# A change to a kernel

A Trainium2 kernel in raw Bass. Each change is traced through the code before it is run; then its result is given, and at the end why.

## The inputs

From the reference program:

~~~python
kernel_name = 'mk_hybrid_d2_jaxref_r8_7d5246'
~~~

The reference program's inputs, by name, type and shape:

~~~text
L0_attn_a_x: float32 [1, 1024, 256]
L0_attn_a_Wq: float32 [256, 256]
L0_attn_a_Wk: float32 [256, 256]
L0_attn_a_Wv: float32 [256, 256]
L0_attn_a_Wo: float32 [256, 256]
L0_attn_b_w_in: float32 [1024, 256]
L0_attn_b_w_out: float32 [256, 512]
L0_attn_b_conv_w: float32 [512, 1, 4]
L0_attn_b_conv_b: float32 [512]
L0_attn_b_D: float32 [512]
L0_ffn_w12: float32 [8, 256, 256]
L0_ffn_w3: float32 [8, 256, 128]
L0_ffn_router_w: float32 [8, 256]
L0_ffn_expert_bias: float32 [8]
L0_ffn_sw1: float32 [1024, 256]
L0_ffn_sw2: float32 [1024, 256]
L0_ffn_sw3: float32 [256, 1024]
L1_attn_a_A_log: float32 [256, 16]
L1_attn_a_D: float32 [256]
L1_attn_a_x_proj_w: float32 [160, 256]
L1_attn_a_dt_proj_w: float32 [256, 128]
L1_attn_a_dt_proj_b: float32 [256]
L1_attn_b_Wq: float32 [256, 4096]
L1_attn_b_Wk: float32 [256, 512]
L1_attn_b_Wv: float32 [256, 512]
L1_attn_b_Wo: float32 [4096, 256]
L1_attn_b_q_norm_w: float32 [128]
L1_attn_b_k_norm_w: float32 [128]
L1_ffn_gate_w: float32 [16, 256]
L1_ffn_wg: float32 [16, 256, 128]
L1_ffn_wu: float32 [16, 256, 128]
L1_ffn_wd: float32 [16, 128, 256]
~~~

## The kernel

This version passes the check below. Parts that the changes do not touch are left out, as marked.

~~~python
from contextlib import ExitStack
import concourse.bass as bass
from concourse import mybir
F32 = mybir.dt.float32
F32R = mybir.dt.float32r
BF16 = mybir.dt.bfloat16
U32 = mybir.dt.uint32
I32 = mybir.dt.int32
ALU = mybir.AluOpType
ACT = mybir.ActivationFunctionType
AX = mybir.AxisListType.X
P = 128
T, D = 1024, 256
NT = T // P
DC = D // P
HALF = 512
# ... lines 17 to 22 stand in the diff
        self.eng, self.sem, self.n = eng, sem, 0
    def then(self, ins):
        self.n += 1
        ins.then_inc(self.sem, 1)
        self.eng.wait_ge(self.sem, self.n)
class Sems:
    def __init__(self, nc, tag):
        self.nc, self.tag, self.all = nc, tag, []
    def __enter__(self):
        return self
    def __call__(self, name):
        self.all.append(self.nc.alloc_semaphore(f"{self.tag}_{name}"))
# ... lines 35 to 38 left out
class Core:
    def __init__(self, nc, ctx):
        def sb(name, shape, dt=F32):
            return ctx.enter_context(nc.sbuf_tensor(name, shape, dt))
        self.nc = nc
        self.x = sb("stream", [P, NT, D])
        self.xnT = sb("xnT", [P, DC, T])
        self.xnT_high = sb("xnT_high", [P, DC, T], F32R)
        self.xnT_low = sb("xnT_low", [P, DC, T], F32R)
        self.ident = sb("ident", [P, P])
        self.zeros = sb("zeros", [P, HALF], BF16)
        self.minus_half = sb("minus_half", [P, NT])
        self.acc = ctx.enter_context(nc.psum_tensor("acc", [P, 4, HALF], F32))
        self.aux = ctx.enter_context(nc.psum_tensor("aux", [P, 4, HALF], F32))
def start(i):
    return isinstance(i, int) and i == 0
def pipeline(eng, steps, stages, body, done=0, lead=None):
# ... lines 56 to 69 left out
def three(w_high, w_low, x_high, x_low):
    return ((w_high, x_high), (w_high, x_low), (w_low, x_high))
def constants(nc, core, x_dram):
    with ExitStack() as ctx:
        sem = ctx.enter_context(Sems(nc, "start"))
        x_in = sem("x_in")
        filled = sem("filled")
# ... lines 77 to 82 left out
        def _(pool):
            pool.memset(core.ident[:, :], 0.0).then_inc(filled, 1)
            pool.wait_ge(filled, 1)
            pool.affine_select(out=core.ident[:, :], in_=core.ident[:, :], compare_op=ALU.not_equal,
                               fill=1.0, base=0, pattern=[[-1, P]], channel_multiplier=1)
# ... lines 88 to 94 stand in the diff
        self.whole = whole
# ... lines 96 to 102 stand in the diff
        self.rstd_ready = sem("rstd_ready")
        self.xn_ready = sem("xn_ready")
        self.turned = sem("turned")
        self.xnT_ready = sem("xnT_ready")
        self.high_ready = sem("xnT_high_ready")
        self.low_ready = sem("xnT_low_ready")
    def vector(self, dve):
        c = self.core
        def statistics(q):
            for t in (2 * q, 2 * q + 1):
                dve.bn_stats(self.stats[:, t, :], c.x[:, t, :]).then_inc(self.stats_done, 1)
            for t in (2 * q, 2 * q + 1):
                dve.wait_ge(self.stats_done, t + 1)
                dve.bn_aggr(self.mv[:, t, :], self.stats[:, t, :]).then_inc(self.var_ready, 1)
# ... lines 117 to 123 stand in the diff
            pair = slice(2 * q * P, (2 * q + 2) * P)
            dve.tensor_tensor(c.xnT_low[:, :, pair], c.acc[:, q, :].rearrange("p (k t) -> p k t", k=DC),
                              c.xnT_high[:, :, pair].bitcast(F32), ALU.subtract).then_inc(self.low_ready, 1)
# ... lines 127 to 133 left out
    def gpsimd(self, pool):
        for q in range(NT // 2):
            two = slice(2 * q, 2 * q + 2)
            pool.wait_ge(self.var_ready, 2 * q + 2)
            pool.tensor_scalar(self.rstd[:, two], self.mv[:, two, 1], LN_EPS, None, ALU.add).then_inc(self.eps_added, 1)
# ... lines 139 to 150 left out
    def scalar(self, act):
        c = self.core
        for q in range(NT // 2):
            act.wait_ge(self.turned, q + 1)
            act.activation(c.xnT_high[:, :, 2 * q * P:(2 * q + 2) * P],
                           c.acc[:, q, :].rearrange("p (k t) -> p k t", k=DC), ACT.Copy).then_inc(self.high_ready, 1)
        for q in range(NT // 2 if self.whole else 0):
            act.wait_ge(self.low_ready, q + 1)
            act.activation(c.xnT[:, :, 2 * q * P:(2 * q + 2) * P],
                           c.acc[:, q, :].rearrange("p (k t) -> p k t", k=DC),
                           ACT.Copy).then_inc(self.xnT_ready, 1)
def ffn_layer(nc, core, tag, up_dram, down_dram, router_dram, bias_dram, slots_dram, y_dram, shared):
    routed = E - shared
    UP = DC * 2 * P
    SLOTS, HIDDEN = 4, 4
    STAGES = 6
# ... lines 167 to 177 stand in the diff
        steps = []
        def dense(i):
            steps.extend(("split", m) for m in splits.get(i, ()))
            steps.extend([("up", i), ("silu", i)])
            if i == 3:
                steps.extend([("round", 0), ("round", 1), ("round", 2)])
            elif i > 3 and i != FRONT:
# ... lines 185 to 194 stand in the diff
            if shared and s == 0:
# ... lines 196 to 211 stand in the diff
            sparse(s)
        dense(FRONT)
        sparse(TILES + 3)
# ... lines 215 to 228 stand in the diff
        if shared:
            w_high = sb("w_high", [P, SLOTS, UP + D], F32R)
            w_low = sb("w_low", [P, SLOTS, UP + D], F32R)
            silu_g = sb("silu_g", [P, 2, HALF])
            hidden = sb("hidden", [P, HIDDEN, HALF])
# ... lines 234 to 241 stand in the diff
        rank = sb("rank", [P, NT, routed])
        falling = sb("falling", [P, NT, routed])
        best = sb("best", [P, 2, NT, routed])
# ... lines 245 to 252 left out
        upto = sb("upto", [P, routed + 1])
        one_each = sb("one_each", [P, routed + 1])
        spot = sb("spot", [P, NT, routed])
# ... lines 256 to 274 stand in the diff
        shifted = sem("shifted")
        exp_ready = sem("exp_ready")
        mask_ready = sem("mask_ready")
# ... lines 278 to 287 stand in the diff
        w_low_by_pool = sem("w_low_by_pool")
        g_ready = sem("g_ready")
        u_ready = sem("u_ready")
# ... lines 291 to 293 left out
        low_ready = sem("low_ready")
        down_done = sem("down_done")
        xs_turned = sem("xs_turned")
# ... lines 297 to 301 left out
        y_ready = sem("y_ready")
        small = sem("small")
        added = sem("added")
        acc, aux = core.acc, core.aux
        def part_cols(s):
            return slice(0 if s < TILES else D, D + P if s >= 3 else D)
        def w_split(m):
            e = LOADS[m]
# ... lines 310 to 316 stand in the diff
        @block.sync
        def _(sp):
            sp.dma_start(w_router[:, :, :], router_dram).then_inc(router_in, 16)
            if bias_dram is not None:
                sp.dma_start(bias[:, :], bias_dram.rearrange("(a e) -> a e", a=1).to_broadcast([P, routed])).then_inc(router_in, 16)
            for m, e in enumerate(LOADS):
                if m >= STAGES:
                    sp.wait_ge(w_low_by_pool if by_pool[m - STAGES] else w_low_ready, low_count(m - STAGES))
                sp.dma_start(w[:, m % STAGES, 0:UP], up_dram[e:e + 1].rearrange("a p k n -> (a p) (k n)")).then_inc(w_in[m % STAGES], 16)
                sp.dma_start(w[:, m % STAGES, UP:], down_dram[e:e + 1].rearrange("a p n -> (a p) n")).then_inc(w_in[m % STAGES], 16)
            def load(s):
                sp.dma_start(xs[:, s % RING, :], slots_dram[s * P:(s + 1) * P, :]).then_inc(tile_in[s % RING], 16)
# ... lines 329 to 347 stand in the diff
            pool.memset(mask[:, NT:NT + 1, :], 0.0).then_inc(set_up, 1)
            pool.memset(one_each[:, :], 1.0).then_inc(set_up, 1)
            pool.memset(tiles[:, 0:1], 0.0).then_inc(set_up, 1)
            pool.iota(limits[:, :], [[P, LIMITS]], base=0, channel_multiplier=0,
# ... lines 352 to 358 stand in the diff
                if by_pool[m]:
                    split_high, split_low = w_split(m)
                    pool.wait_ge(w_high_ready, m + 1)
# ... lines 362 to 378 stand in the diff
                act.wait_ge(w_in[m % STAGES], 32 * (m // STAGES) + 32)
                if SLOTS <= LOADS[m] < shared:
                    act.wait_ge(down_done, 2 * (LOADS[m] - SLOTS) + 2)
                act.activation(w_split(m)[0], w[:, m % STAGES, :], ACT.Copy).then_inc(w_high_ready, 1)
            def silu(n):
                act.wait_ge(g_ready, n + 1)
                if n >= 2:
# ... lines 386 to 405 stand in the diff
                elif kind == "silu":
                    silu(n)
                elif kind == "share" and not shared:
                    act.wait_ge(shifted, 1)
                    act.activation(probs[:, :, :], select[:, :, :], ACT.Exp).then_inc(exp_ready, 1)
                elif kind == "round":
# ... lines 412 to 414 left out
                    act.activation(high[:, n % SLOTS], hidden[:, n % HIDDEN], ACT.Copy).then_inc(high_ready, 1)
                elif kind == "part":
                    cols = part_cols(n)
                    act.wait_ge(xs_turned, n + 1)
                    if n >= 3:
                        act.wait_ge(risen, n - 2)
                    act.activation(part_high[:, n % 3, cols], aux[:, n % 2, cols], ACT.Copy).then_inc(part_high_ready, 1)
                elif kind == "gate":
                    act.wait_ge(risen, n)
                    if n >= 4:
# ... lines 425 to 427 left out
                        act.activation(y_tile[:, m % 4, :], aux[:, 2 + n % 2, D:2 * D], ACT.Copy).then_inc(y_ready, 1)
# ... lines 429 to 433 left out
        def _(dve):
            def split(m):
                if not by_pool[m]:
                    split_high, split_low = w_split(m)
                    dve.wait_ge(w_high_ready, m + 1)
                    dve.tensor_tensor(split_low, w[:, m % STAGES, :], split_high.bitcast(F32),
                                      ALU.subtract).then_inc(w_low_ready, 1)
            def hide(n):
                dve.wait_ge(silu_ready, n + 1)
                dve.wait_ge(u_ready, n + 1)
                if n >= HIDDEN:
                    dve.wait_ge(low_ready, n - HIDDEN + 1)
# ... lines 446 to 456 stand in the diff
            def over(stat_ap):
                return stat_ap.unsqueeze(2).to_broadcast(wide)
            if shared:
                dve.wait_ge(exp_ready, 1)
                s.then(dve.tensor_scalar(select[:], select[:], 1.0, None, ALU.add))
                s.then(dve.reciprocal(probs[:], select[:]))
# ... lines 463 to 469 stand in the diff
                s.then(dve.tensor_tensor(rank[:], key, over((stat if j else top)[:]), ALU.is_equal))
                s.then(dve.tensor_tensor(rank[:], rank[:], falling[:], ALU.mult))
                s.then(dve.tensor_reduce(stat[:], rank[:], AX, ALU.max))
                s.then(dve.tensor_tensor(best[:, j], rank[:], over(stat[:]), ALU.is_equal))
# ... lines 474 to 484 stand in the diff
            dve.wait_ge(ranked, 1)
            few = [P, routed, LIMITS]
            s.then(dve.tensor_tensor(over_limit[:], count.unsqueeze(2).to_broadcast(few),
                                     limits[:].unsqueeze(1).to_broadcast(few), ALU.is_gt))
            s.then(dve.tensor_reduce(tiles[:, 1:], over_limit[:], AX, ALU.add))
            s.then(dve.tensor_tensor_scan(upto[:], one_each[:], tiles[:], 0.0, ALU.mult, ALU.add))
            s.then(dve.scalar_tensor_tensor(spot[:], upto[:, 0:routed].unsqueeze(1).to_broadcast(wide), float(P), before,
# ... lines 492 to 503 stand in the diff
                    s.then(dve.reciprocal(stat[:], stat[:]))
                    s.then(dve.tensor_tensor(probs[:], probs[:], over(stat[:]), ALU.mult))
                dve.wait_ge(index_ready, 1)
                s.then(dve.tensor_tensor(pick[:], best[:], probs[:].unsqueeze(1).to_broadcast(both), ALU.mult))
                s.then(dve.tensor_reduce(share[:], pick[:], AX, ALU.add))
                s.then(dve.tensor_tensor(stat[:], share[:, 0, :], share[:, 1, :], ALU.add))
# ... lines 510 to 515 stand in the diff
                elif kind == "hide":
                    hide(n)
                elif kind == "share":
                    shares()
                elif kind == "round":
                    dve.wait_ge(high_ready, n + 1)
                    dve.tensor_tensor(low[:, n % SLOTS], hidden[:, n % HIDDEN], high[:, n % SLOTS].bitcast(F32),
                                      ALU.subtract).then_inc(low_ready, 1)
                elif kind == "part":
                    cols = part_cols(n)
# ... lines 526 to 531 stand in the diff
                        dve.wait_ge(xs_turned, n)
                    dve.tensor_tensor(s_hidden[:, (n - 1) % 3, :], s_silu[:, n % 2, :], aux[:, 2 + n % 2, P:2 * P],
                                      ALU.mult).then_inc(s_hidden_ready, 1)
# ... lines 535 to 542 stand in the diff
                    dve.tensor_tensor(core.x[:, 2 * q:2 * q + 2, :], core.x[:, 2 * q:2 * q + 2, :],
                                      acc[:, q, :].rearrange("p (t d) -> p t d", t=2), ALU.add).then_inc(added, 1)
        @block.tensor
        def _(pe):
            expert = {}
            def choose():
                if len(expert) < TILES:
                    s = len(expert)
                    expert[s] = pe.value_load(tile_expert[0:1, s:s + 1], min_val=0, max_val=routed - 1)
            def up(n):
# ... lines 553 to 563 stand in the diff
                        pe.wait_ge(part_low_ready, TILES + 2 + g)
                    if n == FRONT + 1:
                        pe.wait_ge(y_ready, TILES - 1 + (1 - g))
                    for k in range(DC):
                        cols = slice(k * 2 * P + g * P, k * 2 * P + (g + 1) * P)
                        tokens = slice(n % 2 * HALF, (n % 2 + 1) * HALF)
# ... lines 570 to 579 stand in the diff
                pe.wait_ge(low_ready, n + 1)
                for t in range(NT // 2):
                    tile = n % 2 * (NT // 2) + t
# ... lines 583 to 587 left out
            def turn(s):
                if shared and s == 0:
                    pe.wait_ge(silu_ready, FRONT - 1)
                elif shared and s == 1:
                    pe.wait_ge(hidden_ready, FRONT - 1)
                elif s >= 2:
                    pe.wait_ge(part_low_ready, s - 1)
                if s < TILES:
                    pe.wait_ge(tile_in[s % RING], 16 * (s // RING) + 16)
# ... lines 597 to 601 left out
                last.then_inc(xs_turned, 1)
# ... lines 603 to 605 left out
            def rise(s):
                if s == 1:
# ... lines 608 to 620 stand in the diff
                    pe.wait_ge(y_ready, s - 5)
                pe.wait_ge(part_low_ready, s)
                r = (s - 1) % 3
                if s - 1 < TILES:
                    for k in range(DC):
                        rows = slice(k * P, (k + 1) * P)
# ... lines 627 to 629 left out
                if s >= 4:
                    for m, (a, b) in enumerate(three(part_high[:, r, D:], part_low[:, r, D:],
                                                     *sparse_weights(s - 4, slice(UP, UP + D)))):
                        last = pe.matmul(aux[:, 2 + s % 2, D:2 * D], a, b, start=m == 0, stop=m == 2)
# ... lines 634 to 647 stand in the diff
                up(1)
            pe.wait_ge(mask_ready, 1)
            pe.matmul(acc[:, 1, 0:(NT + 1) * routed], earlier[:, :], mask[:, :, :].rearrange("p t e -> p (t e)"),
# ... lines 651 to 656 left out
            if not shared:
                pe.wait_ge(experts_ready, 1)
# ... lines 659 to 665 stand in the diff
            for kind, n in steps:
                if kind == "up":
# ... lines 668 to 681 left out
def gqa_layer(nc, core, wq_dram, wkv_dram, wo_dram, norm_w_dram, cos_dram, sin_dram):
    with ExitStack() as ctx:
        def sb(name, shape, dt=F32):
            return ctx.enter_context(nc.sbuf_tensor(f"gqa_{name}", shape, dt))
        sem = ctx.enter_context(Sems(nc, "gqa"))
        norm = Norm(nc, core, ctx, sem, "gqa", whole=False)
# ... lines 688 to 765 left out
        acc, aux = core.acc, core.aux
# ... lines 767 to 771 left out
        def width(j):
# ... lines 773 to 777 left out
        def upto(value, total):
# ... lines 779 to 825 left out
        def _(pool):
# ... lines 827 to 831 left out
            pool.affine_select(out=below[:, :], in_=below[:, :], compare_op=ALU.is_ge, fill=-BIG,
                               base=0, pattern=[[-1, P]], channel_multiplier=1).then_inc(made, 1)
# ... lines 834 to 863 left out
        def _(act):
# ... lines 865 to 881 left out
            def split(i, j):
                if j % NT == 0:
                    h = 4 * i + j // NT
                    s = j // NT % 2
                    act.wait_ge(w_q_in[s], 16 * (2 * i + j // (2 * NT)) + 16)
                    if not (start(i) and j < 2 * NT):
                        act.wait_ge(projected, 2 * h - 2)
                    act.activation(w_q_high[:, s, :], w_q[:, s, :], ACT.Copy).then_inc(w_q_high_ready, 1)
# ... lines 890 to 1007 left out
            def split(i, j):
                if j % NT == 0:
                    s = j // NT % 2
                    dve.wait_ge(w_q_high_ready, 4 * i + j // NT + 1)
                    dve.tensor_tensor(w_q_low[:, s, :], w_q[:, s, :], w_q_high[:, s, :].bitcast(F32), ALU.subtract).then_inc(w_q_low_ready, 1)
# ... lines 1013 to 1153 left out
STACK = 3 * HD0
UNITS = 12
def masked_attention_layer(nc, core, wq_dram, wk_dram, wv_dram, wo_dram, slots_dram):
    SCALE = 1.0 / T ** 0.5
    HALVES = (0, 2, 1, 3)
    LOADS = 6
    LAG = 6
    RING = 6
# ... lines 1162 to 1167 left out
        steps, units = [], PAIRS * UNITS
# ... lines 1169 to 1193 left out
    steps = order()
    def places():
        place, before, had, left = {}, {}, [None] * 3, [0.0] * 3
        pe = dve = act = 0.0
        for kind, n in steps:
# ... lines 1199 to 1221 left out
    with ExitStack() as ctx:
        def sb(name, shape, dt=F32):
            return ctx.enter_context(nc.sbuf_tensor(f"mat_{name}", shape, dt))
        sem = ctx.enter_context(Sems(nc, "mat"))
        norm = Norm(nc, core, ctx, sem, "mat", whole=False)
# ... lines 1227 to 1231 left out
        after = sb("after", [P, P])
# ... lines 1233 to 1255 left out
        ring = [core.xnT[:, 0, :], core.xnT[:, 1, :]]
# ... lines 1257 to 1264 left out
        w_low_ready = sem("w_low_ready")
        wo_in = sem("wo_in")
        ones_in = sem("ones_in")
        cleared = sem("cleared")
# ... lines 1269 to 1276 left out
        low_ready = sem("low_ready")
# ... lines 1278 to 1306 left out
        acc, aux = core.acc, core.aux
        slots = [acc[:, 0:2, :], acc[:, 2:4, :], aux[:, 0:2, :]]
        place, before = places()
# ... lines 1310 to 1321 left out
        def _(sp):
# ... lines 1323 to 1326 left out
            for g in range(2):
                sp.dma_start(qk[64 * g + STACK:64 * g + STACK + 1, :, 1, :].bitcast(F32),
                             outT_head[0:1, :].unsqueeze(1).to_broadcast([1, PAIRS, T])).then_inc(ones_in, 16)
            def rows(p, side, r):
                return [qk[64 * g + r * HD0:64 * g + (r + 1) * HD0, p, side, :].bitcast(F32) for g in range(2)]
            def stack(p):
                sp.wait_ge(low_ready, 2 if p < PAIRS // 2 else 4)
                half = p // 4
                for side, parts in ((0, (high, high, low)), (1, (high, low, high))):
                    for r, part in enumerate(parts):
                        for g in range(2):
                            a = (2 * (p % 4) + g) * HD0
                            sp.dma_start(rows(p, side, r)[g], part[a:a + HD0, 2 * side + half, :].bitcast(F32)).then_inc(qk_in[p], 16)
            for p in range(3):
                stack(p)
            for p in range(PAIRS):
                sp.wait_ge(row_ready, p + 1)
                for g in range(2):
                    sp.dma_start(qk[64 * g + STACK:64 * g + STACK + 1, p, 0, :].rearrange("a (t q) -> a t q", t=NT).bitcast(F32),
                                 row[g * NT:(g + 1) * NT, p % 2, :].bitcast(F32)).then_inc(row_in[p % 2], 16)
# ... lines 1347 to 1354 stand in the diff
            pool.memset(outT_head[0:1, :], 1.0).then_inc(made, 1)
            norm.gpsimd(pool)
# ... lines 1357 to 1362 left out
            pool.iota(masked_keys[:, :], [[-P, NT]], base=T - 1, channel_multiplier=-1,
                      allow_small_or_imprecise_dtypes=True).then_inc(made, 1)
            pool.memset(v_now[:, :, :, HD0:HD0 + 1], 1.0).then_inc(made, 1)
            pool.wait_ge(made, 9)
            for g in range(2):
                rows = slice(64 * g, 64 * g + 64)
                pool.affine_select(out=pick[rows], in_=pick[rows], compare_op=ALU.not_equal, fill=1.0,
                                   base=0, pattern=[[64, 2], [-1, P]], channel_multiplier=1).then_inc(made, 1)
                pool.wait_ge(made, 10 + 3 * g)
                pool.affine_select(out=below[rows], in_=below[rows], compare_op=ALU.is_ge, fill=-BIG,
                                   base=0, pattern=[[64, 2], [-1, P]], channel_multiplier=1).then_inc(made, 1)
                pool.wait_ge(made, 11 + 3 * g)
                pool.affine_select(out=below_k[rows], in_=below_k[rows], compare_op=ALU.is_ge, fill=-BIG,
                                   base=0, pattern=[[-64, 2], [1, P]], channel_multiplier=-1).then_inc(made, 1)
                pool.wait_ge(made, 12 + 3 * g)
            pool.affine_select(out=top[:, :], in_=top[:, :], compare_op=ALU.not_equal, fill=BIG,
                               base=-(T - 1), pattern=[[P, NT]], channel_multiplier=1).then_inc(made, 1)
            pool.affine_select(out=after[:, :], in_=after[:, :], compare_op=ALU.is_ge, fill=1.0,
                               base=0, pattern=[[1, P]], channel_multiplier=-1).then_inc(made, 1)
# ... lines 1382 to 1515 left out
        def _(pe):
# ... lines 1517 to 1519 left out
            for n, m in enumerate(HALVES):
                if n >= 2:
                    pe.wait_ge(low_ready, n - 1)
                for h in range(2):
                    for k in range(DC):
                        cols = slice(m * P, (m + 1) * P)
                        tokens = slice(h * HALF, (h + 1) * HALF)
# ... lines 1527 to 1530 left out
            for t in range(NT):
                for k in range(DC):
                    tokens = slice(t * P, (t + 1) * P)
# ... lines 1534 to 1557 left out
            def add_mask(s, at, mask):
                for j in range(2):
                    for g in range(2):
                        rows = slice(64 * g, 64 * g + 64)
                        last = pe.matmul(s[:, g, at:at + P], pick[rows, j, :], mask[rows, j, :], start=False, stop=j == 1)
                return last
            def query(n):
# ... lines 1565 to 1570 left out
                for g in range(2):
                    rows = slice(64 * g, 64 * g + STACK)
# ... lines 1573 to 1680 left out
def conv_layer(nc, core, in_dram, out_dram, channel_dram):
    with ExitStack() as ctx:
        def sb(name, shape, dt=F32):
            return ctx.enter_context(nc.sbuf_tensor(f"conv_{name}", shape, dt))
        sem = ctx.enter_context(Sems(nc, "conv"))
        norm = Norm(nc, core, ctx, sem, "conv", whole=False)
# ... lines 1687 to 1700 left out
        w_low_ready = sem("w_low_ready")
# ... lines 1702 to 1711 left out
        acc, aux = core.acc, core.aux
# ... lines 1713 to 1776 left out
        def _(pe):
# ... lines 1778 to 1782 left out
            for f in range(NC + 2):
                if f < NC:
                    pe.wait_ge(w_low_ready, f + 1)
                    for w, done, read in ((0, xi_done, xi_ready), (1, gate_done, gate_ready)):
                        if f >= 1:
                            pe.wait_ge(read, f)
                        for h in range(2):
                            for k in range(DC):
                                tokens = slice(h * HALF, (h + 1) * HALF)
# ... lines 1792 to 1803 left out
def scan_layer(nc, core, in_dram, bc_dram, dt_dram, channel_dram, a_log_dram):
    with ExitStack() as ctx:
        def sb(name, shape, dt=F32):
            return ctx.enter_context(nc.sbuf_tensor(f"scan_{name}", shape, dt))
        sem = ctx.enter_context(Sems(nc, "scan"))
        norm = Norm(nc, core, ctx, sem, "scan")
# ... lines 1810 to 1833 left out
        low_ready = sem("low_ready")
        bc_done = sem("bc_done")
        split = sem("split")
# ... lines 1837 to 1852 left out
        y_ready = sem("y_ready")
        y_turned = sem("y_turned")
        added = sem("added")
        acc, aux = core.acc, core.aux
# ... lines 1857 to 1972 left out
        def _(pe):
# ... lines 1974 to 2013 left out
            for q in range(NT // 2):
                pe.wait_ge(y_ready, DC)
# ... lines 2016 to 2020 left out
def store(nc, core, out_dram):
    with ExitStack() as ctx:
        stored = ctx.enter_context(nc.semaphore("stored"))
        block = ctx.enter_context(nc.Block())
        @block.sync
        def _(sp):
# ... lines 2027 to 2034 stand in the diff
        masked_attention_layer(nc, core, a["a0_wq"], a["a0_wk"], a["a0_wv"], a["a0_wo"], slots_dram)
        ffn_layer(nc, core, "f1", a["f0_up"], a["f0_down"], a["f0_router"], a["f0_bias"], slots_dram, y_dram, 8)
# ... lines 2037 to 2043 left out
def layouts(inputs):
    import numpy as np
    i = {k: np.asarray(v) for k, v in inputs.items()}
    def rows(w):
# ... lines 2048 to 2097 left out
~~~

## The check

Each version is built for the chip and then run in the instruction-level simulator with its race detector on. The run must end, and the outputs must be finite and agree with the reference within bounds. A version can fail by a data race, a semaphore race, a deadlock, NaN or inf, wrong values, a read of memory that it has not written, or a refusal by the build. The simulator fills memory that was never written with NaN and refuses most reads of bytes that still belong to an earlier tile.

## Change 1, to the kernel above

~~~diff
--- before.py
+++ after.py
@@ -17,6 +17,7 @@
 LN_EPS = 1e-5
 E = 16
 FFN_TILES = 2 * NT + E - 1
+ROW = D + 16
 BIG = 1e30
 class Steps:
     def __init__(self, eng, sem):
@@ -88,7 +89,7 @@
             pool.memset(core.zeros[:, :], 0.0)
             pool.memset(core.minus_half[:, :], -0.5)
 class Norm:
-    def __init__(self, nc, core, ctx, sem, tag, whole=True):
+    def __init__(self, nc, core, ctx, sem, tag, whole=True, width=D):
         def sb(name, shape, dt=F32):
             return ctx.enter_context(nc.sbuf_tensor(f"{tag}_{name}", shape, dt))
         self.core = core
@@ -96,7 +97,7 @@
         self.stats = sb("ln_stats", [P, NT, 6])
         self.mv = sb("ln_mean_var", [P, NT, 2])
         self.rstd = sb("ln_rstd", [P, NT])
-        self.xn = sb("ln_xn", [P, NT, D])
+        self.xn = sb("ln_xn", [P, NT, width])
         self.stats_done = sem("stats_done")
         self.var_ready = sem("var_ready")
         self.eps_added = sem("eps_added")
@@ -117,7 +118,7 @@
         def scale(q):
             dve.wait_ge(self.rstd_ready, q + 1)
             for t in (2 * q, 2 * q + 1):
-                dve.tensor_scalar(self.xn[:, t, :], c.x[:, t, :], self.mv[:, t, 0:1], self.rstd[:, t:t + 1],
+                dve.tensor_scalar(self.xn[:, t, 0:D], c.x[:, t, :], self.mv[:, t, 0:1], self.rstd[:, t:t + 1],
                                   ALU.subtract, ALU.mult).then_inc(self.xn_ready, 1)
         def low(q):
             dve.wait_ge(self.high_ready, q + 1)
@@ -167,11 +168,11 @@
     RING = 8
     TILES = 2 * NT + routed - 1
     LIMITS = T // P
-    FRONT = 10
-    LOADS = (0, 8, 9, 1, 10, 11, 2, 12, 13, 3, 14, 15, 4, 5, 6, 7) if shared else tuple(range(E))
+    FRONT = 8
+    LOADS = (8, 9, 0, 10, 11, 1, 12, 13, 2, 14, 15, 3, 4, 5, 6, 7) if shared else tuple(range(E))
     place = {e: m for m, e in enumerate(LOADS)}
-    by_pool = [e >= shared and (shared > 0 or e < E // 2) for e in LOADS]
-    splits = {2: (4, 5, 6), 3: (7, 8), 4: (9, 10), 5: (11,), 6: (12,), 7: (13,), 9: (14,)}
+    by_pool = [e >= shared if shared else e < 6 for e in LOADS]
+    splits = {2: (8, 9, 10), 3: (11,), 5: (12,), 6: (13,)}
     def low_count(m):
         return sum(by_pool[i] == by_pool[m] for i in range(m + 1))
     def order():
@@ -185,10 +186,10 @@
                 steps.append(("round", i - 1))
             steps.append(("hide", i))
             if i == 3:
-                steps.extend([("down", 0), ("down", 1), ("share", 0)])
+                steps.extend([("share", 0), ("down", 0), ("down", 1)])
             elif 3 < i < FRONT or i >= FRONT + 2:
                 steps.append(("down", i - 2))
-            steps.extend(("back", t) for t in {12: (0,), 13: (1, 2), 14: (3, 4), 15: (5,)}.get(i, ()))
+            steps.extend(("back", t) for t in {11: (0,), 12: (1,), 13: (2,), 14: (3,)}.get(i, ()))
         def sparse(s):
             if s < TILES + 3:
                 steps.extend([("turn", s), ("part", s)])
@@ -196,16 +197,16 @@
                 steps.append(("round", FRONT - 1))
             if shared and s < 2:
                 steps.append(("down", FRONT - 2 + s))
-            if shared and s == 2:
-                steps.append(("split", 15))
+            if shared and s in (4, 8):
+                steps.append(("split", 13 + s // 4))
             if s >= 1:
                 steps.extend([("rise", s), ("gate", s)])
         if not shared:
-            steps.extend(("split", m) for m in range(E // 2, E))
+            steps.extend(("split", m) for m in range(8, E))
             steps.append(("share", 0))
             for s in range(TILES + 4):
                 sparse(s)
-            return steps + [("back", t) for t in range(NT)]
+            return steps + [("back", q) for q in range(NT // 2)]
         for i in range(2, FRONT):
             dense(i)
         for s in range(TILES + 3):
@@ -215,14 +216,14 @@
         for i in range(FRONT + 1, 2 * shared):
             dense(i)
         steps.append(("round", 2 * shared - 1))
-        steps.extend([("back", 6), ("back", 7), ("down", 2 * shared - 2), ("down", 2 * shared - 1)])
+        steps.extend([("down", 2 * shared - 2), ("down", 2 * shared - 1)])
         return steps
     steps = order()
     with ExitStack() as ctx:
         def sb(name, shape, dt=F32):
             return ctx.enter_context(nc.sbuf_tensor(f"{tag}_{name}", shape, dt))
         sem = ctx.enter_context(Sems(nc, tag))
-        norm = Norm(nc, core, ctx, sem, tag, whole=False)
+        norm = Norm(nc, core, ctx, sem, tag, whole=False, width=ROW)
         w = sb("w", [P, STAGES, UP + D])
         ws_high = sb("ws_high", [P, routed, UP + D], F32R)
         ws_low = sb("ws_low", [P, routed, UP + D], F32R)
@@ -234,8 +235,9 @@
             high = sb("high", [P, SLOTS, HALF], F32R)
             low = sb("low", [P, SLOTS, HALF], F32R)
         w_router = sb("w_router", [P, DC, routed])
-        w_router_high = sb("w_router_high", [P, DC, routed], F32R)
-        w_router_low = sb("w_router_low", [P, DC, routed], F32R)
+        w_router_parts = sb("w_router_parts", [P, DC, 2 * routed], F32R)
+        logitsT = sb("logitsT", [2 * routed, T])
+        fold = sb("fold", [2 * routed, routed])
         bias = sb("bias", [P, routed])
         probs = sb("probs", [P, NT, routed])
         select = sb("select", [P, NT, routed])
@@ -256,19 +258,31 @@
         pick = sb("pick", [P, 2, NT, routed])
         index = sb("index", [P, 2, NT], U32)
         tile_number = sb("tile_number", [1, TILES])
-        passed = sb("passed", [1, TILES, routed])
+        passed = sb("passed", [P, TILES, routed])
+        ends = sb("ends", [P, 2, routed])
+        slot_number = sb("slot_number", [P, TILES])
+        begun = sb("begun", [P, 2, TILES])
+        aside = sb("aside", [P, TILES])
+        y_index = sb("y_index", [P, TILES], U32)
         tile_expert = sb("tile_expert", [1, TILES], I32)
         share = sb("share", [P, 2, NT])
-        xs = sb("xs", [P, RING, D])
+        second = sb("second", [P, NT, ROW])
+        xs = sb("xs", [P, RING, ROW])
         part_high = sb("part_high", [P, 3, D + P], F32R)
         part_low = sb("part_low", [P, 3, D + P], F32R)
         s_silu = sb("s_silu", [P, 2, P])
         s_hidden = sb("s_hidden", [P, 3, P])
         y_tile = sb("y_tile", [P, 4, D])
-        y_back = (norm.xn, core.xnT[:, :, :].rearrange("p k (a d) -> p (k a) d", d=D))
+        y_back = (norm.xn[:, :, 0:D], core.xnT[:, :, :].rearrange("p k (a d) -> p (k a) d", d=D))
         router_in = sem("router_in")
         w_router_high_ready = sem("w_router_high_ready")
         w_router_low_ready = sem("w_router_low_ready")
+        fold_ready = sem("fold_ready")
+        logitsT_done = sem("logitsT_done")
+        logitsT_ready = sem("logitsT_ready")
+        second_ready = sem("second_ready")
+        aside_ready = sem("aside_ready")
+        y_index_ready = sem("y_index_ready")
         set_up = sem("set_up")
         iota_done = sem("iota_done")
         logits_ready = sem("logits_ready")
@@ -278,10 +292,11 @@
         ranked = sem("ranked")
         index_ready = sem("index_ready")
         experts_ready = sem("experts_ready")
+        ends_ready = sem("ends_ready")
         scattered = sem("scattered")
         tile_in = [sem(f"tile_in{r}") for r in range(RING)]
         y_stored = [sem(f"y_stored{r}") for r in range(4)]
-        gathered = [sem(f"gathered{t}") for t in range(NT)]
+        gathered = [sem(f"gathered{q}") for q in range(NT // 2)]
         w_in = [sem(f"w_in{r}") for r in range(STAGES)]
         w_high_ready = sem("w_high_ready")
         w_low_ready = sem("w_low_ready")
@@ -310,7 +325,7 @@
             if e >= shared:
                 return ws_high[:, e - shared, :], ws_low[:, e - shared, :]
             return w_high[:, e % SLOTS, :], w_low[:, e % SLOTS, :]
-        logits = aux[:, 2, 0:NT * routed].rearrange("p (t e) -> p t e", e=routed)
+        logits = acc[:, 0, 0:NT * routed].rearrange("p (t e) -> p t e", e=routed)
         before = acc[:, 1, 0:NT * routed].rearrange("p (t e) -> p t e", e=routed)
         count = acc[:, 1, NT * routed:(NT + 1) * routed]
         block = ctx.enter_context(nc.Block())
@@ -329,19 +344,25 @@
             sp.wait_ge(scattered, 16 * 2 * NT)
             for s in range(RING):
                 load(s)
-            for s in range(1, TILES + 5):
-                if s + RING - 1 < TILES:
-                    sp.wait_ge(xs_turned, s)
-                    load(s + RING - 1)
-                if s >= 5:
-                    n = s - 5
-                    sp.wait_ge(y_ready, n + 1)
-                    sp.dma_start(y_dram[n * P:(n + 1) * P, :], y_tile[:, n % 4, :]).then_inc(y_stored[n % 4], 16)
+            for s in range(1, TILES - RING + 1):
+                sp.wait_ge(xs_turned, s)
+                sp.wait_ge(y_index_ready, s)
+                load(s + RING - 1)
+            for r in range(4):
+                sp.wait_ge(y_stored[r], 16 * ((TILES - r + 3) // 4))
+            for q in range(NT // 2):
+                for j in range(2):
+                    rows = y_dram[j * T + 2 * q * P:j * T + (2 * q + 2) * P, :]
+                    sp.dma_start(y_back[j][:, 2 * q:2 * q + 2, :], rows.rearrange("(a p) d -> p a d", p=P)).then_inc(gathered[q], 16)
         @block.gpsimd
         def _(pool):
-            for t in range(NT):
-                pool.iota(falling[:, t, :], [[-1, routed]], base=routed, channel_multiplier=0,
+            pool.iota(falling[:, :, :], [[0, NT], [-1, routed]], base=routed, channel_multiplier=0,
+                      allow_small_or_imprecise_dtypes=True).then_inc(iota_done, 1)
+            for j, to in enumerate((norm.xn, second)):
+                pool.iota(to[:, :, D:], [[P, NT], [0, ROW - D]], base=j * T, channel_multiplier=1,
                           allow_small_or_imprecise_dtypes=True).then_inc(iota_done, 1)
+            pool.tensor_tensor(fold[:, :], core.ident[0:2 * routed, 0:routed], core.ident[0:2 * routed, routed:2 * routed],
+                               ALU.add).then_inc(fold_ready, 1)
             norm.gpsimd(pool)
             pool.memset(ones[:, :], 1.0).then_inc(set_up, 1)
             pool.memset(earlier[:, :], 0.0).then_inc(set_up, 1)
@@ -352,7 +373,9 @@
                       allow_small_or_imprecise_dtypes=True).then_inc(set_up, 1)
             pool.iota(tile_number[:, :], [[1, TILES]], base=0, channel_multiplier=0,
                       allow_small_or_imprecise_dtypes=True).then_inc(set_up, 1)
-            pool.wait_ge(set_up, 7)
+            pool.iota(slot_number[:, :], [[P, TILES]], base=0, channel_multiplier=1,
+                      allow_small_or_imprecise_dtypes=True).then_inc(set_up, 1)
+            pool.wait_ge(set_up, 8)
             pool.affine_select(out=earlier[:, :], in_=earlier[:, :], compare_op=ALU.is_ge, fill=1.0,
                                base=0, pattern=[[-1, P]], channel_multiplier=1).then_inc(set_up, 1)
             for m in range(E):
@@ -362,17 +385,18 @@
                     pool.tensor_tensor(split_low, w[:, m % STAGES, :], split_high.bitcast(F32),
                                        ALU.subtract).then_inc(w_low_by_pool, 1)
             pool.wait_ge(index_ready, 1)
+            pool.wait_ge(iota_done, 3)
+            pool.wait_ge(norm.xn_ready, NT)
+            pool.wait_ge(second_ready, 1)
             for t in range(NT):
-                for j in range(2):
+                for j, rows in enumerate((norm.xn, second)):
                     pool.indirect_dma_start(slots_dram[:, :], bass.IndirectOffsetOnAxis(index[:, j, t:t + 1], 0),
-                                            norm.xn[:, t, :], None).then_inc(scattered, 16)
-            pool.wait_ge(scattered, 16 * 2 * NT)
-            for r in range(4):
-                pool.wait_ge(y_stored[r], 16 * ((TILES - r + 3) // 4))
-            for t in range(NT):
-                for j in range(2):
-                    pool.indirect_dma_start(y_back[j][:, t, :], None, y_dram[0:TILES * P, :],
-                                            bass.IndirectOffsetOnAxis(index[:, j, t:t + 1], 0)).then_inc(gathered[t], 16)
+                                            rows[:, t, :], None).then_inc(scattered, 16)
+            for s in range(TILES):
+                pool.wait_ge(y_index_ready, s + 1)
+                pool.wait_ge(y_ready, s + 1)
+                pool.indirect_dma_start(y_dram[:, :], bass.IndirectOffsetOnAxis(y_index[:, s:s + 1], 0),
+                                        y_tile[:, s % 4, :], None).then_inc(y_stored[s % 4], 16)
         @block.scalar
         def _(act):
             def split(m):
@@ -386,20 +410,26 @@
                     act.wait_ge(hidden_ready, n - 1)
                 act.activation(silu_g[:, n % 2], aux[:, n % 2 * 2, :], ACT.Silu).then_inc(silu_ready, 1)
             act.wait_ge(router_in, 32 if bias_dram is not None else 16)
-            act.activation(w_router_high[:, :, :], w_router[:, :, :], ACT.Copy).then_inc(w_router_high_ready, 1)
-            split(0)
+            act.activation(w_router_parts[:, :, 0:routed], w_router[:, :, :], ACT.Copy).then_inc(w_router_high_ready, 1)
+            for m in range(4):
+                split(m)
             norm.scalar(act)
+            for h in range(2):
+                act.wait_ge(logitsT_done, h + 1)
+                act.activation(logitsT[:, h * HALF:(h + 1) * HALF], aux[0:2 * routed, 2 + h, :], ACT.Copy).then_inc(logitsT_ready, 1)
+            for m in (4, 5):
+                split(m)
             if shared:
-                split(1)
-                split(2)
                 act.wait_ge(logits_ready, 1)
                 act.activation(select[:, :, :], logits, ACT.Exp, scale=-1.0).then_inc(exp_ready, 1)
-                split(3)
+            for m in (6, 7):
+                split(m)
+            if shared:
                 silu(0)
+            act.wait_ge(norm.xn_ready, NT)
+            act.activation(second[:, :, 0:D], norm.xn[:, :, 0:D], ACT.Copy).then_inc(second_ready, 1)
+            if shared:
                 silu(1)
-            else:
-                for m in range(1, E // 2):
-                    split(m)
             for kind, n in steps:
                 if kind == "split":
                     split(n)
@@ -446,11 +476,11 @@
                 dve.tensor_tensor(hidden[:, n % HIDDEN], silu_g[:, n % 2], aux[:, n % 2 * 2 + 1, :],
                                   ALU.mult).then_inc(hidden_ready, 1)
             dve.wait_ge(w_router_high_ready, 1)
-            dve.tensor_tensor(w_router_low[:, :, :], w_router[:, :, :], w_router_high[:, :, :].bitcast(F32),
+            dve.tensor_tensor(w_router_parts[:, :, routed:], w_router[:, :, :], w_router_parts[:, :, 0:routed].bitcast(F32),
                               ALU.subtract).then_inc(w_router_low_ready, 1)
             norm.vector(dve)
             if shared:
-                split(0)
+                split(2)
             s = Steps(dve, small)
             wide = [P, NT, routed]
             both = [P, 2, NT, routed]
@@ -463,7 +493,7 @@
                 s.then(dve.tensor_tensor(select[:], probs[:], bias[:, :].unsqueeze(1).to_broadcast(wide), ALU.add))
             else:
                 dve.wait_ge(logits_ready, 1)
-            dve.wait_ge(iota_done, NT)
+            dve.wait_ge(iota_done, 1)
             key = select[:] if shared else logits
             for j in range(2):
                 s.then(dve.tensor_reduce((stat if j else top)[:], key, AX, ALU.max))
@@ -474,11 +504,11 @@
                 if j == 0:
                     s.then(dve.scalar_tensor_tensor(select[:], best[:, 0], -BIG, key, ALU.mult, ALU.add))
                     key = select[:]
-            dve.wait_ge(set_up, 8)
+            dve.wait_ge(set_up, 9)
             dve.tensor_tensor(mask[:, 0:NT, :], best[:, 0], best[:, 1], ALU.add).then_inc(mask_ready, 1)
             if shared:
                 hide(0)
-                split(3)
+                split(5)
                 hide(1)
             else:
                 dve.tensor_tensor(select[:], logits, over(top[:]), ALU.subtract).then_inc(shifted, 1)
@@ -492,12 +522,22 @@
                                             ALU.mult, ALU.add))
             s.then(dve.tensor_tensor(pick[:], best[:], spot[:].unsqueeze(1).to_broadcast(both), ALU.mult))
             dve.tensor_reduce(index[:], pick[:], AX, ALU.max).then_inc(index_ready, 1)
+            many = [1, TILES, routed]
+            s.then(dve.tensor_tensor(passed[0:1], upto[0:1, 1:].unsqueeze(1).to_broadcast(many),
+                                     tile_number[:].unsqueeze(2).to_broadcast(many), ALU.is_le))
+            s.then(dve.tensor_reduce(tile_number[:], passed[0:1], AX, ALU.add))
+            dve.tensor_scalar(tile_expert[:], tile_number[:], routed - 1.0, None, ALU.min).then_inc(experts_ready, 1)
+            s.then(dve.tensor_scalar(ends[:, 0], upto[:, 0:routed], float(P), None, ALU.mult))
+            dve.tensor_tensor(ends[:, 1], ends[:, 0], count, ALU.add).then_inc(ends_ready, 1)
             def shares():
-                many = [1, TILES, routed]
-                s.then(dve.tensor_tensor(passed[:], upto[0:1, 1:].unsqueeze(1).to_broadcast(many),
-                                         tile_number[:].unsqueeze(2).to_broadcast(many), ALU.is_le))
-                s.then(dve.tensor_reduce(tile_number[:], passed[:], AX, ALU.add))
-                dve.tensor_scalar(tile_expert[:], tile_number[:], routed - 1.0, None, ALU.min).then_inc(experts_ready, 1)
+                each = [P, TILES, routed]
+                dve.wait_ge(ends_ready, 1)
+                for b in range(2):
+                    s.then(dve.tensor_tensor(passed[:], ends[:, b].unsqueeze(1).to_broadcast(each),
+                                             slot_number[:].unsqueeze(2).to_broadcast(each), ALU.is_le))
+                    s.then(dve.tensor_reduce(begun[:, b], passed[:], AX, ALU.add))
+                s.then(dve.tensor_tensor(aside[:], begun[:, 1], begun[:, 0], ALU.subtract))
+                dve.tensor_scalar(aside[:], aside[:], 2.0 * T, 2.0 * T, ALU.mult, ALU.add).then_inc(aside_ready, 1)
                 if not shared:
                     dve.wait_ge(exp_ready, 1)
                     s.then(dve.tensor_reduce(stat[:], probs[:], AX, ALU.add))
@@ -510,6 +550,7 @@
                 s.then(dve.tensor_scalar(stat[:], stat[:], 1e-9 if shared else 1e-20, None, ALU.add))
                 s.then(dve.reciprocal(stat[:], stat[:]))
                 s.then(dve.tensor_tensor(share[:], share[:], stat[:].unsqueeze(1).to_broadcast([P, 2, NT]), ALU.mult))
+                dve.wait_ge(aside_ready, 1)
             for kind, n in steps:
                 if kind == "split":
                     split(n)
@@ -526,6 +567,10 @@
                     dve.wait_ge(part_high_ready, n + 1)
                     dve.tensor_tensor(part_low[:, n % 3, cols], aux[:, n % 2, cols], part_high[:, n % 3, cols].bitcast(F32),
                                       ALU.subtract).then_inc(part_low_ready, 1)
+                    if n < TILES:
+                        dve.wait_ge(tile_in[n % RING], 16 * (n // RING) + 16)
+                        dve.tensor_tensor(y_index[:, n:n + 1], xs[:, n % RING, D:D + 1], aside[:, n:n + 1],
+                                          ALU.add).then_inc(y_index_ready, 1)
                 elif kind == "gate" and n - 1 < TILES:
                     dve.wait_ge(s_silu_ready, n)
                     if n >= 4:
@@ -535,8 +580,10 @@
                 elif kind == "back":
                     dve.wait_ge(gathered[n], 32)
                     for j in range(2):
-                        s.then(dve.scalar_tensor_tensor(core.x[:, n, :], y_back[j][:, n, :], share[:, j, n:n + 1],
-                                                        core.x[:, n, :], ALU.mult, ALU.add))
+                        for t in (2 * n, 2 * n + 1):
+                            last = dve.scalar_tensor_tensor(core.x[:, t, :], y_back[j][:, t, :], share[:, j, t:t + 1],
+                                                            core.x[:, t, :], ALU.mult, ALU.add)
+                        s.then(last)
             if shared:
                 for q in range(4):
                     dve.wait_ge(down_done, 2 * shared - 1 + q // 2)
@@ -553,11 +600,9 @@
                 e = n // 2
                 if n % 2 == 0:
                     pe.wait_ge(w_low_ready, low_count(place[e]))
-                if n == 5:
+                if n == 3:
                     pe.wait_ge(experts_ready, 1)
                 for g, ready in ((0, g_ready), (1, u_ready)):
-                    if n == 1 and g == 0:
-                        pe.wait_ge(exp_ready, 1)
                     if n >= 2:
                         pe.wait_ge(hidden_ready if g else silu_ready, n - 1)
                     if n == FRONT:
@@ -570,10 +615,10 @@
                         for m, (a, b) in enumerate(three(w_high[:, e % SLOTS, cols], w_low[:, e % SLOTS, cols],
                                                          core.xnT_high[:, k, tokens], core.xnT_low[:, k, tokens])):
                             last = pe.matmul(aux[:, n % 2 * 2 + g, :], a, b, start=k + m == 0, stop=(k, m) == (DC - 1, 2))
-                        if 5 <= n < FRONT:
+                        if 3 <= n < FRONT:
                             choose()
                     last.then_inc(ready, 1)
-                if 5 <= n < FRONT:
+                if 3 <= n < FRONT:
                     choose()
             def down(n):
                 s = n // 2 % SLOTS
@@ -608,13 +653,11 @@
                     if shared:
                         pe.wait_ge(hidden_ready, FRONT)
                     else:
-                        pe.wait_ge(w_low_ready, E // 2)
-                    pe.wait_ge(w_low_by_pool, E // 2)
+                        pe.wait_ge(w_low_ready, E - sum(by_pool))
+                    pe.wait_ge(w_low_by_pool, sum(by_pool))
                 elif s == 2:
                     if shared:
                         pe.wait_ge(silu_ready, FRONT)
-                    else:
-                        pe.wait_ge(shifted, 1)
                 else:
                     pe.wait_ge(s_hidden_ready, min(s - 2, TILES))
                 if s >= 6:
@@ -634,14 +677,20 @@
                 last.then_inc(risen, 1)
             norm.tensor(pe)
             pe.wait_ge(w_router_low_ready, 1)
+            for q in range(NT // 2):
+                pe.wait_ge(norm.low_ready, q + 1)
+                for k in range(DC):
+                    tokens = slice(2 * q * P, (2 * q + 2) * P)
+                    for m, x in enumerate((core.xnT_high, core.xnT_low)):
+                        last = pe.matmul(aux[0:2 * routed, 2 + q // 2, q % 2 * D:(q % 2 + 1) * D], w_router_parts[:, k, :],
+                                         x[:, k, tokens], start=k + m == 0, stop=k + m == DC)
+                if q % 2:
+                    last.then_inc(logitsT_done, 1)
+            pe.wait_ge(fold_ready, 1)
             for t in range(NT):
-                pe.wait_ge(norm.low_ready, t // 2 + 1)
-                for k in range(DC):
-                    rows = slice(t * P, (t + 1) * P)
-                    for m, (a, b) in enumerate(three(core.xnT_high[:, k, rows], core.xnT_low[:, k, rows],
-                                                     w_router_high[:, k, :], w_router_low[:, k, :])):
-                        last = pe.matmul(aux[:, 2, t * routed:(t + 1) * routed], a, b, start=k + m == 0,
-                                         stop=(k, m) == (DC - 1, 2))
+                pe.wait_ge(logitsT_ready, t // 4 + 1)
+                last = pe.matmul(acc[:, 0, t * routed:(t + 1) * routed], logitsT[:, t * P:(t + 1) * P], fold[:, :],
+                                 start=True, stop=True)
             last.then_inc(logits_ready, 1)
             if shared:
                 up(0)
@@ -659,7 +708,7 @@
                 for s in range(TILES):
                     choose()
             def clear():
-                pe.wait_ge(index_ready, 1)
+                pe.wait_ge(ends_ready, 1)
                 for q in range(4):
                     pe.matmul(acc[:, q, :], core.zeros[:, 0:P], core.zeros[:, :], start=True, stop=True,
                               skip_group_check=True)
@@ -1347,8 +1396,8 @@
                 if p < PAIRS - 3:
                     stack(p + 3)
             nothing = core.zeros[:, :].bitcast(F32)
-            sp.dma_start(slots_dram[0:FFN_TILES * P, :].rearrange("(s p) d -> p s d", p=P),
-                         nothing.unsqueeze(1).to_broadcast([P, FFN_TILES, D])).then_inc(cleared, 16)
+            sp.dma_start(slots_dram.rearrange("r w -> (r w)").rearrange("(s p d) -> p s d", p=P, d=ROW // 2),
+                         nothing[:, 0:ROW // 2].unsqueeze(1).to_broadcast([P, 2 * FFN_TILES, ROW // 2])).then_inc(cleared, 16)
             sp.wait_ge(cleared, 16)
         @block.gpsimd
         def _(pool):
@@ -2027,8 +2076,8 @@
             sp.dma_start(out_dram.rearrange("(n p) d -> p n d", p=P), core.x[:, :, :]).then_inc(stored, 16)
             sp.wait_ge(stored, 16)
 def build(nc, a, out_dram):
-    slots_dram = nc.dram_tensor("tokens_by_slot", (FFN_TILES * P, D), F32, kind="Internal").ap()
-    y_dram = nc.dram_tensor("outputs_by_slot", (FFN_TILES * P, D), F32, kind="Internal").ap()
+    slots_dram = nc.dram_tensor("tokens_by_slot", (FFN_TILES * P, ROW), F32, kind="Internal").ap()
+    y_dram = nc.dram_tensor("outputs_by_choice", (4 * T, D), F32, kind="Internal").ap()
     with ExitStack() as ctx:
         core = Core(nc, ctx)
         constants(nc, core, a["x"])
~~~

### Trace

1. The diff, hunk by hunk.
 - `ROW = D + 16` (272); `Norm` takes `width`, so `ln_xn` is `[P, NT, width]` and the scale writes columns `0:D`.
 - `ffn_layer` schedule: `FRONT` 8, new `LOADS`, `by_pool`, `splits`, "back" by pairs, unshared "split" steps as `range(8, E)`.
 - Buffers: `w_router_parts`, `logitsT`, `fold`, `passed` on 128 partitions, `ends`, `slot_number`, `begun`, `aside`, `y_index`, `second`, a wider `xs`; new semaphores; `gathered` per pair.
 - `logits` moves from aux bank 2 to acc bank 0.
 - SP: shorter load loop, plain gather of `y_dram`. Pool: iotas, `fold`, row-with-index scatter, scatter of `y_tile` by `y_index`.
 - ACT: splits 0 to 7 ahead of the steps, `logitsT` copies, `second` copy.
 - DVE: `split(2)`, `split(5)`, expert numbers moved ahead of `shares`, `y_index` in "part", "back" by pairs.
 - PE: `experts_ready` at `n == 3`, no `exp_ready` wait, `rise` counts from `by_pool`, router through `logitsT`, `clear` on `ends_ready`.
 - Slots clear reshaped; `slots_dram` and `y_dram` resized.

2. Shapes of the clear. `slots_dram` has 31*128*272 = 1,079,296 elements; `(s p d)` with p=128, d=136 gives s=62, and the broadcast is `[P, 2 * FFN_TILES, ROW // 2]` = `[128, 62, 136]`. The source is `zeros`, 512 bf16 viewed as 256 fp32, sliced 0:136. This closes.

3. Router path. `w_router_parts` is one F32R tensor: ACT writes `0:routed`, DVE `routed:`. PE writes `aux[0:2*routed, 2 + q//2, ...]`, two groups per bank in succession, each with its own `start`. The second start clears bits, not data, as the Trainium skill's PSUM page states, and the first group is finished by then. ACT reads after `logitsT_done`; PE waits `logitsT_ready` 1 then 2 before the fold matmuls, so `up(1)` writing aux 2 and 3 comes after those reads even without `exp_ready`.

4. Are acc bank 0's norm values still needed when the fold matmuls write `acc[:, 0, ...]`? PE has waited `norm.low_ready` up to 4 by then, and DVE's low subtraction comes after ACT's high copy. Closed. `clear` on `ends_ready` follows every DVE read of `count`, and in the shared layer the `exp_ready` wait precedes it.

5. Slots to choices. A filled row carries `j*T + token` in column D. `aside` is 2T*(begun1 − begun0 + 1): 0 inside an expert's range, 2T elsewhere. Filled rows land in 0..2047; zeroed or stale rows land in 2048..4095, inside `4 * T`. SP reads only rows below 2T. Several empty slots can name row 2048; the Trainium skill says a repeated scatter index keeps one writer's data, and that row is never read. Whether the detector objects to those repeated writes cannot be settled from the printed lines.

6. Ring of `xs`. DVE reads column D after `tile_in[n % RING]` reaches 16*(n//8)+16; SP's load of s+7 waits `xs_turned` s and `y_index_ready` s, so tile 8 (s=1) replaces tile 0 after both readers. For TILES=23, s ends at 15 and loads tile 22. Closed. `y_index` is `[P, TILES]`, one column per tile, with no reuse.

7. Shared layer, `LOADS = (8, 9, 0, 10, 11, 1, 12, 13, 2, 14, 15, 3, 4, 5, 6, 7)`. `by_pool` is true at m = 0,1,3,4,6,7,9,10. DVE splits are needed at 2,5,8,11,12,13,14,15.
 - DVE's list: `split(2)`, `split(5)`, steps 8 in `dense(2)`, 11 in `dense(3)`, 12 in `dense(5)`, 13 in `dense(6)`, 14 at s=4, 15 at s=8. All eight are present.
 - ACT: 0..3, 4,5, 6,7, then the same steps, with 9 and 10 in `dense(2)`. All sixteen are present.
 - Expert 4 at m=12 waits `down_done` 2; `down(0)`, `down(1)` stand in `dense(3)`. m=13 waits 4, after `down(3)` in `dense(5)`. m=14 waits 6, after `down(5)` in `dense(7)`. m=15 waits 8, after `down(7)` at s=1. No cycle here.
 - SP load 11 waits `w_low_ready` 2, given by `split(5)` after `hide(0)`, which needs only `up(0)` and `silu(0)`. Closed.

8. Does the second copy stall Pool? ACT does it after `silu(0)`, which needs `up(0)` and so m=2 only. Pool's scatter waits `second_ready` after its splits 9 and 10, whose `w_high_ready` ACT gives later in `dense(2)`. ACT waits on nothing of the scatter before that point. Closed.

9. Unshared layer: `by_pool = [... else e < 6 ...]`, `LOADS = tuple(range(E))`. Pool lowers m = 0..5, six increments of `w_low_by_pool`. DVE must lower m = 6..15, ten increments of `w_low_ready`. Where does DVE call `split`?
 - `if shared: split(2)`: skipped.
 - `if shared: hide(0); split(5); hide(1)`, `else:` only the `shifted` subtraction.
 - the steps loop, fed by `steps.extend(("split", m) for m in range(8, E))`: m = 8..15.
 The DVE body is printed without a gap between `def split` and the "back" branch, so m = 6 and 7 are lowered by no engine. ACT does split 6 and 7 before its steps loop, which writes only the high halves.

10. Counts that follow. `w_low_ready` reaches 8 and stops. SP's load 12 waits `low_count(6)` = 1 and load 13 waits 2, which splits 8 and 9 supply; loads 14 and 15 wait 3 and 4. So all loads proceed and DVE's splits 8..15 finish.
 - `rise(1)` on PE: `pe.wait_ge(w_low_ready, E - sum(by_pool))` = 16 − 6 = 10. With 8 it never passes. Before the change the wait was `E // 2` = 8 against DVE's 8 splits.
 - PE stops there, `risen` stays at 0, ACT's "gate" waits on it, Pool waits `y_ready`, and SP waits `xs_turned`.

11. Is an unshared layer built? The printed call is `ffn_layer(... "f1", ..., 8)`; further calls stand in lines left out. `FFN_TILES = 2 * NT + E - 1` is 31, the tile count of `routed` = 16, which the shared layer (23) does not need; `bias_dram is not None` and every `not shared` branch serve such a call, and the diff retunes that branch. The evidence is strong though the call itself is unseen.

12. Weighing. The missing DVE splits 6 and 7 hang `rise(1)` on every schedule of the unshared layer. The repeated row 2048 in the `y_dram` scatter is only a possible complaint. Shared-layer waits, ring reuse and PSUM banks closed. The forecast is a hang: PE waits for `w_low_ready` 10 while only 8 increments exist.

Verdict before the run: it deadlocks (chance of passing: 4 in 100).

### Result

The version failed with a data race.

~~~text
RaceCondition: Single-core race (core 0)
WRITE(outputs_by_choice) without proper synchronization with prior op WRITE(outputs_by_choice) that updates f1_y_stored3 to 16, but this WRITE only waited on f1_y_stored3 >= 0 since its last clear or decrement (128 increments before that are not counted). Both are SDMA packets (numbered per (queue, engine) ring, over the whole run, in the order their producers registered them): prior is packets on SWDGE queue 0 (qPoolDynamic) engines 0,1,2,3,4,5,6,7,8,9,10,11,12,13,14,15 (#19 on engine 0); current is packets on SWDGE queue 0 (qPoolDynamic) engines 13,14,15 (#21 on engine 0): the two DMAs spray [cut]
Prior Instruction I-2996 :  PL DMACopy out=[dt.float32@outputs_by_choice_set:[[256, 4096], [1, 256]]] in=[dt.float32@f1_y_tile_set+768:[[1024, 128], [1, 256]], dt.uint32@f1_y_index_set+3:[[23, 128], [1, 1]], R[Pool_last_index_2994]] queue=qPoolDynamic mode=Copy oob_is_err=True cce_op=AluOpType.bypass single_packet=False ant_dge_precooked=False  update:S[f1_y_stored3]+=16
Current Instruction I-3006 :  PL DMACopy out=[dt.float32@outputs_by_choice_set:[[256, 4096], [1, 256]]] in=[dt.float32@f1_y_tile_set+256:[[1024, 128], [1, 256]], dt.uint32@f1_y_index_set+5:[[23, 128], [1, 1]], R[Pool_last_index_3004]] queue=qPoolDynamic mode=Copy oob_is_err=True cce_op=AluOpType.bypass single_packet=False ant_dge_precooked=False  update:S[f1_y_stored1]+=16
~~~

## Trying a fix

The message pairs two writes of outputs_by_choice: the scatter of y_tile 3, which updates f1_y_stored3, and that of y_tile 5, current on engines 13, 14, 15. Pool waits y_ready and y_index_ready, never tile 3's store. The clear leaves 0 in column D of empty slots, and aside adds 2T, so they all name row 2048: the case step 5 left open. The line ALU.mult, ALU.add with 2.0 * T set it off. Each empty slot needs its own row, in later layers with stale column D too. So aside becomes 2T + slot number there, 0 in filled slots, and a maximum drops the stale value; waiting between scatters would leave repeats inside one DMA. Step 9's missing DVE splits 6 and 7 are added as well.

~~~diff
--- before.py
+++ after.py
@@ -513,4 +513,6 @@
             else:
                 dve.tensor_tensor(select[:], logits, over(top[:]), ALU.subtract).then_inc(shifted, 1)
+                for m in (6, 7):
+                    split(m)
             dve.wait_ge(ranked, 1)
             few = [P, routed, LIMITS]
@@ -538,5 +540,6 @@
                     s.then(dve.tensor_reduce(begun[:, b], passed[:], AX, ALU.add))
                 s.then(dve.tensor_tensor(aside[:], begun[:, 1], begun[:, 0], ALU.subtract))
-                dve.tensor_scalar(aside[:], aside[:], 2.0 * T, 2.0 * T, ALU.mult, ALU.add).then_inc(aside_ready, 1)
+                s.then(dve.tensor_scalar(slot_number[:], slot_number[:], 2.0 * T, None, ALU.add))
+                dve.scalar_tensor_tensor(aside[:], aside[:], 1.0, slot_number[:], ALU.add, ALU.mult).then_inc(aside_ready, 1)
                 if not shared:
                     dve.wait_ge(exp_ready, 1)
@@ -571,5 +574,5 @@
                         dve.wait_ge(tile_in[n % RING], 16 * (n // RING) + 16)
                         dve.tensor_tensor(y_index[:, n:n + 1], xs[:, n % RING, D:D + 1], aside[:, n:n + 1],
-                                          ALU.add).then_inc(y_index_ready, 1)
+                                          ALU.max).then_inc(y_index_ready, 1)
                 elif kind == "gate" and n - 1 < TILES:
                     dve.wait_ge(s_silu_ready, n)
@@ -2078,5 +2081,5 @@
 def build(nc, a, out_dram):
     slots_dram = nc.dram_tensor("tokens_by_slot", (FFN_TILES * P, ROW), F32, kind="Internal").ap()
-    y_dram = nc.dram_tensor("outputs_by_choice", (4 * T, D), F32, kind="Internal").ap()
+    y_dram = nc.dram_tensor("outputs_by_choice", (2 * T + FFN_TILES * P, D), F32, kind="Internal").ap()
     with ExitStack() as ctx:
         core = Core(nc, ctx)
~~~

Filled slots keep rows 0 to 2047 and empty ones take 2048 plus their slot, at most 2048 + 3967 = 6015 of 6016 rows, so no two scatter writes of a layer share a row. SBUF use is unchanged. In the unshared layer w_low_ready now reaches 10, in the order low_count expects. ACT gives splits 6 and 7 before its steps, so no cycle appears. The remaining risk is a further fault behind the left-out lines. Chance of passing: 82 in 100.

The patched version passed the check.

The run passes, and the race in `f1` is gone. The patch cures it: empty slots own their rows, and no wait between scatters was added, so their overlap stays. It costs one more DVE step in `shares` and a larger `y_dram`. The DVE splits of 6 and 7 were never run alone; widening `by_pool` to `e < 8` would be another place to mend that, giving up the new Pool/DVE share. The patched version was not run on a chip.

## Why change 1 failed

The deciding rule is the detector's: two DMA writes of the same bytes need a wait between them, even on one ring, where a later write is not ordered after an earlier one. The Trainium skill's DMA page agrees that completion semaphores are the ordering. Before the change SP stored each tile to its own rows `n * P` onward, so no two stores met.

On a chip the result should be unharmed: SP reads `y_dram` only below row 2T, and the colliding row is never read (not run).

The trace in hindsight. Step 5 went wrong. It reached the place, "Several empty slots can name row 2048", then left it open as repeated writes within one scatter and excused it because the row is never read. It did not ask whether consecutive scatters, on different `y_stored` semaphores, are ordered. With 23*128 - 2048 = 896 empty slots in `f1`, at least 7 tiles hold one, on any input. Even if the reuse of `y_tile` orders tiles four apart, which likely stands in left-out lines, 7 tiles so spaced would need 25, and there are 23. Step 12 therefore wrongly ranked it as "only a possible complaint".

Steps 9 and 10 stand for the unshared branch: `w_low_ready` gets 8 increments against a wait of 10. The first run stopped at the race in `f1`, which the missing splits do not touch, and the patched version supplies both splits, so the hang itself was never run. Any call that builds an unshared layer stands in left-out lines.

To carry over. When a change scatters padding rows to a spare destination, count the padding slots and check whether separate scatters can name the same row with no wait between them. That the row is never read spares the result but does not satisfy the race detector.
